# Two-block graph attention stack with normalisation, residuals and top-16 attention

A Trainium2 kernel in raw Bass, and a series of changes to it. Each change is traced through the code, then its result is given.

Each batch passes through four stages, A to D: normalisation and projection, four-head attention, the second attention with its residual, and a last normalised attention that keeps the 16 largest weights per row. `run` staggers the stages by `LAG`, so one step works on four consecutive batches; the first four and last three steps are unrolled and the rest run in a `Fori` of two steps. Sync issues the loads, PE does transposes and matmuls, ACT the exponentials and most PSUM copies, DVE the scores and reductions, and Pool the normalisation, the masks of stage D and the output stores. Buffers that live across stages have two slots chosen by `k % 2`, and the eight PSUM banks are shared in the order listed in `USERS`. Counting semaphores order the engines: most often a wait at `count()` means this batch's producer is done, and `count(1)` or `count(2)` means an earlier batch's reader is done.

## The inputs

The reference program's inputs, by name, type and shape:

~~~text
x: float32 [32, 256, 256]
adj: int32 [32, 256, 256]
L0_gnn_W1: float32 [256, 512]
L0_gnn_att_src1: float32 [4, 128]
L0_gnn_att_dst1: float32 [4, 128]
L0_gnn_b1: float32 [512]
L0_gnn_W2: float32 [512, 256]
L0_gnn_att_src2: float32 [1, 256]
L0_gnn_att_dst2: float32 [1, 256]
L0_gnn_b2: float32 [256]
L1_gnn_W: float32 [256, 256]
L1_gnn_a: float32 [512, 1]
~~~

## The kernel

This version passes the check below.

~~~python
from contextlib import ExitStack
import concourse.bass as bass
from concourse import mybir
ALU = mybir.AluOpType
ACT = mybir.ActivationFunctionType
F32 = mybir.dt.float32
F32R = mybir.dt.float32r
BF16 = mybir.dt.bfloat16
I32 = mybir.dt.int32
P = 128
NEG = -9.0e15
SLOPE = 0.2
EPS = 1e-5
LOWEST = -3.0e38
STAGES = "ABCD"
LAG = {"A": 0, "B": 1, "C": 2, "D": 3}
class Batch:
    def __init__(self, j, k):
        self.j, self.k = j, k
    @property
    def slot(self):
        return self.k % 2
    @property
    def index(self):
        return self.k if self.j is None else self.j * 2 + self.k
    def count(self, before=0):
        return self.k + 1 - before if self.j is None else self.j * 2 + (self.k + 1 - before)
    def dma_count(self, before=0):
        n = (self.k - before) // 2 + 1
        return 16 * n if self.j is None else self.j * 16 + 16 * n
def wait(eng, sem, value):
    if isinstance(value, int) and value <= 0:
        return
    eng.wait_ge(sem, value)
def settle(eng, passed):
    eng.sem_inc(passed)
def gat_stack(nc, x, adj, w1, att_src1, att_dst1, b1, w2, att_src2, att_dst2, b2, w3, a3, out):
    NB, N, D = x.shape
    H, F = att_src1.shape
    NC = N // P
    KC = D // P
    D2 = w2.shape[1]
    D3 = w3.shape[1]
    TOP = 16
    LAST = NB - 1
    assert NC == 2 and KC == 2 and F == P and H == 4 and D2 == D3 == D == N == 2 * P and NB % 2 == 0
    with ExitStack() as ctx:
        def sb(name, shape, dt=F32):
            return ctx.enter_context(nc.sbuf_tensor(name, shape, dt))
        def sem(name):
            return ctx.enter_context(nc.semaphore(name))
        ident = sb("ident", [P, P])
        ident_bf = sb("ident_bf", [P, P], BF16)
        off_diag = sb("off_diag", [P, NC, N], BF16)
        minus_half = sb("minus_half", [P, NC])
        w1_sb = sb("w1_sb", [P, KC, H * F])
        w2_sb = sb("w2_sb", [P, H, D2 + 2])
        w3_sb = sb("w3_sb", [P, KC, D3 + 2])
        wab1 = sb("wab1", [P, KC, 2 * H])
        att1 = sb("att1", [P, 2, H * F])
        att2 = sb("att2", [P, 2, D2])
        att3 = sb("att3", [P, 2, D3])
        b1_col = sb("b1_col", [P, H])
        b1_less1 = sb("b1_less1", [P, H])
        b2_row = sb("b2_row", [P, D2])
        prod = sb("prod", [P, D2])
        x_a = sb("x_a", [P, 2, NC, D])
        adj_a = sb("adj_a", [P, 2, NC, N], I32)
        bn_a = sb("bn_a", [P, NC, 6])
        mv_a = sb("mv_a", [P, NC, 2])
        nmean_a = sb("nmean_a", [P, NC])
        veps_a = sb("veps_a", [P, NC])
        rstd_a = sb("rstd_a", [P, NC])
        xn_a = sb("xn_a", [P, NC, D])
        hT_a = sb("hT_a", [P, KC, N])
        neg_a = sb("neg_a", [P, NC, N], BF16)
        negT = sb("negT", [P, 2, NC, N], BF16)
        parts_a = sb("parts_a", [P, NC, 2, P])
        terms_a = sb("terms_a", [P, 2, 2, N], F32R)
        xl = sb("xl", [P, 2, NC, H * F])
        e_b = sb("e_b", [P, 2, H, N])
        l_b = sb("l_b", [P, 2, H, N])
        max_b = sb("max_b", [P, 2, H])
        nmax_b = sb("nmax_b", [P, 2, H])
        nlk_b = sb("nlk_b", [P, 2, H])
        p_b = sb("p_b", [P, NC, H, N])
        pn_b = sb("pn_b", [P, NC, H, N])
        sum_b = sb("sum_b", [P, NC, H])
        inv_b = sb("inv_b", [P, NC, H])
        pT_b = sb("pT_b", [P, 2, NC, N])
        u_b = sb("u_b", [P, H, N])
        r_b = sb("r_b", [P, H, N])
        h1T = sb("h1T", [P, 2, H, N])
        x_c = sb("x_c", [P, 2, NC, D])
        xb_c = sb("xb_c", [P, NC, D])
        xl2 = sb("xl2", [P, NC, D2 + 2])
        parts_c = sb("parts_c", [P, NC, 2, P])
        terms_c = sb("terms_c", [P, 2, N], F32R)
        e_c = sb("e_c", [P, NC, N])
        l_c = sb("l_c", [P, NC, N])
        max_c = sb("max_c", [P, NC])
        nmax_c = sb("nmax_c", [P, NC])
        nlk_c = sb("nlk_c", [P, NC])
        p_c = sb("p_c", [P, NC, N])
        sum_c = sb("sum_c", [P, NC])
        inv_c = sb("inv_c", [P, NC])
        pT_c = sb("pT_c", [P, NC, N])
        y = sb("y", [P, 2, NC, D])
        adj_d = sb("adj_d", [P, 2, NC, N], I32)
        bn_d = sb("bn_d", [P, NC, 6])
        mv_d = sb("mv_d", [P, NC, 2])
        nmean_d = sb("nmean_d", [P, NC])
        veps_d = sb("veps_d", [P, NC])
        rstd_d = sb("rstd_d", [P, NC])
        xn_d = sb("xn_d", [P, NC, D])
        hT_d = sb("hT_d", [P, KC, N])
        neg_d = sb("neg_d", [P, NC, N], BF16)
        wh = sb("wh", [P, NC, D3 + 2])
        parts_d = sb("parts_d", [P, NC, 2, P])
        terms_d = sb("terms_d", [P, 2, N], F32R)
        e_d = sb("e_d", [P, NC, N])
        l_d = sb("l_d", [P, NC, N])
        max_d = sb("max_d", [P, NC])
        nmax_d = sb("nmax_d", [P, NC])
        nlk_d = sb("nlk_d", [P, NC])
        p_d = sb("p_d", [P, NC, N])
        sum_d = sb("sum_d", [P, NC])
        inv_d = sb("inv_d", [P, NC])
        top_d = sb("top_d", [P, NC, TOP])
        rest_d = sb("rest_d", [P, NC, N])
        kept_d = sb("kept_d", [P, NC, N])
        pT_d = sb("pT_d", [P, NC, N])
        u_d = sb("u_d", [P, NC, D3])
        r_d = sb("r_d", [P, NC, D3])
        elu_d = sb("elu_d", [P, NC, D3])
        yless1 = sb("yless1", [P, NC, D])
        out_sb = sb("out_sb", [P, NC, D])
        bank_x = [ctx.enter_context(nc.psum_tensor(f"bank_x{i}", [P, 512], F32)) for i in range(2)]
        bank_t = ctx.enter_context(nc.psum_tensor("bank_t", [P, 2, 512], F32))
        bank_p = [ctx.enter_context(nc.psum_tensor(f"bank_p{i}", [P, 512], F32)) for i in range(2)]
        bank_o = [ctx.enter_context(nc.psum_tensor(f"bank_o{i}", [P, 512], F32)) for i in range(2)]
        in_consts = sem("in_consts")
        in_x_a = [sem(f"in_x_a{i}") for i in range(2)]
        in_adj_a = [sem(f"in_adj_a{i}") for i in range(2)]
        in_x_c = [sem(f"in_x_c{i}") for i in range(2)]
        in_adj_d = [sem(f"in_adj_d{i}") for i in range(2)]
        stored = sem("stored")
        id_zero, id_done, od_done, half_done = sem("id_zero"), sem("id_done"), sem("od_done"), sem("half_done")
        idbf_done, parts_zero, parts_done = sem("idbf_done"), sem("parts_zero"), sem("parts_done")
        weights_done = sem("weights_done")
        dve_passed, pool_passed = sem("dve_passed"), sem("pool_passed")
        bn_a_done, mv_a_done, stats_a, rstd_a_done = sem("bn_a_done"), sem("mv_a_done"), sem("stats_a"), sem("rstd_a_done")
        xn_a_done, xnT_a_done, hT_a_done = sem("xn_a_done"), sem("xnT_a_done"), sem("hT_a_done")
        neg_a_done, negT_a_done, negT_done = sem("neg_a_done"), sem("negT_a_done"), sem("negT_done")
        ab_done, hi_a_done, parts_a_done, termsT_a_done, terms_a_done = (
            sem("ab_done"), sem("hi_a_done"), sem("parts_a_done"), sem("termsT_a_done"), sem("terms_a_done"))
        xl_mm = [sem(f"xl_mm{i}") for i in range(NC)]
        xl_done = [sem(f"xl_done{i}") for i in range(NC)]
        t_b_half = [sem(f"t_b_half{i}") for i in range(NC)]
        t_b_done = [sem(f"t_b_done{i}") for i in range(NC)]
        e_b_done = [sem(f"e_b_done{i}") for i in range(NC)]
        nmax_b_done = [sem(f"nmax_b_done{i}") for i in range(NC)]
        nlk_b_done = [sem(f"nlk_b_done{i}") for i in range(NC)]
        l_b_done = [sem(f"l_b_done{i}") for i in range(NC)]
        p_b_done = [sem(f"p_b_done{i}") for i in range(NC)]
        inv_b_done = [sem(f"inv_b_done{i}") for i in range(NC)]
        pn_b_done = [sem(f"pn_b_done{i}") for i in range(NC)]
        pT_b_mm = [sem(f"pT_b_mm{i}") for i in range(H)]
        pT_b_done = [sem(f"pT_b_done{i}") for i in range(H)]
        o_b_head = [sem(f"o_b_head{i}") for i in range(H)]
        o_b_done = [o_b_head[1], o_b_head[3]]
        u_b_done = [sem(f"u_b_done{i}") for i in range(2)]
        r_b_done = [sem(f"r_b_done{i}") for i in range(2)]
        h1_done = [sem(f"h1_done{i}") for i in range(2)]
        xb_done = sem("xb_done")
        xl2_mm = [sem(f"xl2_mm{i}") for i in range(NC)]
        xl2_done = [sem(f"xl2_done{i}") for i in range(NC)]
        hi_c_done, parts_c_done, termsT_c_done, terms_c_done = sem("hi_c_done"), sem("parts_c_done"), sem("termsT_c_done"), sem("terms_c_done")
        t_c_done, e_c_done, nmax_c_done, nlk_c_done, l_c_done, p_c_done = (
            sem("t_c_done"), sem("e_c_done"), sem("nmax_c_done"), sem("nlk_c_done"), sem("l_c_done"), sem("p_c_done"))
        inv_c_done, pT_c_mm, pT_c_done, o_c_done, y_done = (
            sem("inv_c_done"), sem("pT_c_mm"), sem("pT_c_done"), sem("o_c_done"), sem("y_done"))
        bn_d_done, mv_d_done, stats_d, rstd_d_done = sem("bn_d_done"), sem("mv_d_done"), sem("stats_d"), sem("rstd_d_done")
        xn_d_done, xnT_d_done, hT_d_done, neg_d_done = sem("xn_d_done"), sem("xnT_d_done"), sem("hT_d_done"), sem("neg_d_done")
        wh_mm = [sem(f"wh_mm{i}") for i in range(NC)]
        wh_done = [sem(f"wh_done{i}") for i in range(NC)]
        hi_d_done, parts_d_done, termsT_d_done, terms_d_done = sem("hi_d_done"), sem("parts_d_done"), sem("termsT_d_done"), sem("terms_d_done")
        t_d_done, e_d_done, nmax_d_done, nlk_d_done, l_d_done, p_d_done = (
            sem("t_d_done"), sem("e_d_done"), sem("nmax_d_done"), sem("nlk_d_done"), sem("l_d_done"), sem("p_d_done"))
        top8_done, rest_done, top16_done, kept_done = sem("top8_done"), sem("rest_done"), sem("top16_done"), sem("kept_done")
        inv_d_done, pT_d_mm, pT_d_done, o_d_done = sem("inv_d_done"), sem("pT_d_mm"), sem("pT_d_done"), sem("o_d_done")
        u_d_done, r_d_done, elu_done, yless1_done, out_done = sem("u_d_done"), sem("r_d_done"), sem("elu_done"), sem("yless1_done"), sem("out_done")
        USERS = {
            "x0": [("C", xl2_done[0]), ("D", wh_done[0]), ("A", xl_done[0])],
            "x1": [("C", xl2_done[1]), ("D", wh_done[1]), ("A", xl_done[1])],
            "t0": [("B", e_b_done[0]), ("B", e_b_done[1]), ("C", e_c_done)],
            "t1": [("B", e_b_done[0]), ("B", e_b_done[1]), ("D", e_d_done)],
            "p0": [("D", hT_d_done), ("D", terms_d_done), ("A", negT_done),
                   ("B", pT_b_done[0]), ("B", pT_b_done[2]), ("C", pT_c_done)],
            "p1": [("C", terms_c_done), ("A", hT_a_done), ("A", terms_a_done),
                   ("B", pT_b_done[1]), ("B", pT_b_done[3]), ("D", pT_d_done)],
            "o0": [("B", r_b_done[0]), ("C", y_done)],
            "o1": [("A", parts_a_done), ("B", r_b_done[1]), ("D", r_d_done)],
        }
        def bank_free(eng, step, bank, me):
            users = USERS[bank]
            at = [s for _, s in users].index(me)
            whole = all(step[g] for g in STAGES) and step["s"].j is not None
            for n in [(at - 1) % len(users)] if whole else range(len(users)):
                stage, read = users[n]
                before = 0 if n < at else 1
                b = Batch(step["s"].j, step["s"].k - LAG[stage])
                value = b.count(before)
                if isinstance(value, int):
                    value = min(value, NB)
                wait(eng, read, value)
        def run(eng, program):
            def step(j, s):
                on = {g: Batch(j, s - LAG[g]) if j is not None or 0 <= s - LAG[g] <= LAST else None
                      for g in STAGES}
                on["s"] = Batch(j, s)
                program(eng, on)
            first = LAG["D"] + 1
            for s in range(first):
                step(None, s)
            with eng.Fori(0, (NB - first) // 2) as j:
                step(j, first)
                step(j, first + 1)
            for s in range(NB, NB + LAG["D"]):
                step(None, s)
        block = ctx.enter_context(nc.Block())
        def rows(a, b):
            return a[b.index, :, :].rearrange("(c p) d -> p c d", p=P)
        def sync_step(sp, on):
            a, c, d = on["A"], on["C"], on["D"]
            if a:
                wait(sp, xn_a_done, a.count(2))
                sp.dma_start(x_a[:, a.slot], rows(x, a)).then_inc(in_x_a[a.slot], 16)
                wait(sp, neg_a_done, a.count(2))
                sp.dma_start(adj_a[:, a.slot], rows(adj, a)).then_inc(in_adj_a[a.slot], 16)
            if c:
                wait(sp, xb_done, c.count(2))
                sp.dma_start(x_c[:, c.slot], rows(x, c)).then_inc(in_x_c[c.slot], 16)
            if d:
                wait(sp, neg_d_done, d.count(1))
                sp.dma_start(adj_d[:, d.slot], rows(adj, d)).then_inc(in_adj_d[d.slot], 16)
        @block.sync
        def _(sp):
            sp.dma_start(w1_sb[:], w1.rearrange("(k p) n -> p k n", p=P)).then_inc(in_consts, 16)
            sp.dma_start(w2_sb[:, :, 0:D2], w2.rearrange("(k p) n -> p k n", p=P)).then_inc(in_consts, 16)
            sp.dma_start(w3_sb[:, :, 0:D3], w3.rearrange("(k p) n -> p k n", p=P)).then_inc(in_consts, 16)
            for n, v in enumerate((att_src1, att_dst1)):
                sp.dma_start(att1[:, n, :], v.rearrange("(o h) f -> o (h f)", o=1).to_broadcast([P, H * F])).then_inc(in_consts, 16)
            for n, v in enumerate((att_src2, att_dst2)):
                sp.dma_start(att2[:, n, :], v.to_broadcast([P, D2])).then_inc(in_consts, 16)
            for n, half in enumerate((1, 0)):
                sp.dma_start(att3[:, n, :], a3[half * D3:(half + 1) * D3, :].rearrange("d o -> o d").to_broadcast([P, D3])).then_inc(in_consts, 16)
            sp.dma_start(b2_row[:], b2.rearrange("(o d) -> o d", o=1).to_broadcast([P, D2])).then_inc(in_consts, 16)
            with nc.allow_non_contiguous_dma(reason="512 values, once"):
                sp.dma_start(b1_col[:], b1.rearrange("(h p) -> p h", p=P)).then_inc(in_consts, 16)
            run(sp, sync_step)
        CONSTS = 16 * 11
        def pool_step(pool, on):
            a, b, c, d = (on[g] for g in STAGES)
            def rstd(bt, stats, veps, rstd, done, nmean, xin, xn, xn_done, xn_read):
                pool.wait_ge(stats, bt.count())
                wait(pool, xn_done, bt.count(1))
                nc.gpsimd.tensor_tensor(rstd[:], veps[:], minus_half[:], ALU.pow).then_inc(done, 1)
                pool.wait_ge(done, bt.count())
                wait(pool, xn_read, bt.count(1))
                settle(pool, pool_passed)
                for n in range(NC):
                    last = nc.gpsimd.tensor_scalar(xn[:, n, :], xin[:, bt.slot, n, :], nmean[:, n:n + 1],
                                                   rstd[:, n:n + 1], ALU.add, ALU.mult)
                last.then_inc(xn_done, 1)
            def norm(n):
                pool.wait_ge(inv_b_done[n], b.count())
                wait(pool, pT_b_mm[H - 1], b.count(1))
                settle(pool, pool_passed)
                for h in range(H):
                    last = nc.gpsimd.tensor_scalar(pn_b[:, n, h, :], p_b[:, n, h, :], inv_b[:, n, h:h + 1], 1.0,
                                                   ALU.mult, ALU.mult)
                last.then_inc(pn_b_done[n], 1)
            if d:
                rstd(d, stats_d, veps_d, rstd_d, rstd_d_done, nmean_d, y, xn_d, xn_d_done, xnT_d_done)
                pool.wait_ge(in_adj_d[d.slot], d.dma_count())
                wait(pool, e_d_done, d.count(1))
                settle(pool, pool_passed)
                nc.gpsimd.tensor_scalar(neg_d[:], adj_d[:, d.slot], 0.0, NEG, ALU.is_le, ALU.mult).then_inc(neg_d_done, 1)
            if a:
                pool.wait_ge(in_x_a[a.slot], a.dma_count())
                rstd(a, stats_a, veps_a, rstd_a, rstd_a_done, nmean_a, x_a, xn_a, xn_a_done, xnT_a_done)
            if b:
                norm(0)
            if c:
                pool.wait_ge(in_x_c[c.slot], c.dma_count())
                wait(pool, y_done, c.count(1))
                for n in range(NC):
                    last = nc.gpsimd.tensor_tensor(xb_c[:, n, :], x_c[:, c.slot, n, :], b2_row[:], ALU.add)
                last.then_inc(xb_done, 1)
            if b:
                norm(1)
            if d:
                wait(pool, out_done, d.count(1))
                settle(pool, pool_passed)
                nc.gpsimd.tensor_scalar(yless1[:], y[:, d.slot], -1.0, 1.0, ALU.add, ALU.mult).then_inc(yless1_done, 1)
                pool.wait_ge(yless1_done, d.count())
                pool.wait_ge(elu_done, d.count())
                wait(pool, stored, d.count(1) * 16)
                nc.gpsimd.tensor_tensor(out_sb[:], elu_d[:], yless1[:], ALU.add).then_inc(out_done, 1)
                pool.wait_ge(out_done, d.count())
                pool.dma_start(rows(out, d), out_sb[:]).then_inc(stored, 16)
        @block.gpsimd
        def _(pool):
            nc.gpsimd.memset(ident[:], 0.0)
            nc.gpsimd.memset(ident_bf[:], 0.0)
            nc.gpsimd.memset(minus_half[:], -0.5).then_inc(half_done, 1)
            nc.gpsimd.memset(off_diag[:], 1.0).then_inc(id_zero, 1)
            pool.wait_ge(id_zero, 1)
            for m in (ident, ident_bf):
                last = nc.gpsimd.affine_select(out=m[:], in_=m[:], compare_op=ALU.not_equal, fill=1.0, base=0,
                                               pattern=[[-1, P]], channel_multiplier=1)
            last.then_inc(id_done, 1)
            nc.gpsimd.affine_select(out=off_diag[:], in_=off_diag[:], compare_op=ALU.not_equal, fill=0.0, base=0,
                                    pattern=[[P, NC], [-1, N]], channel_multiplier=1).then_inc(od_done, 1)
            pool.wait_ge(half_done, 1)
            pool.wait_ge(in_consts, CONSTS)
            run(pool, pool_step)
            pool.wait_ge(stored, 16 * NB)
        def act_step(act, on):
            a, b, c, d = (on[g] for g in STAGES)
            def exps(n):
                act.wait_ge(l_b_done[n], b.count())
                wait(act, pn_b_done[n], b.count(1))
                for h in range(H):
                    last = nc.scalar.activation(p_b[:, n, h, :], l_b[:, n, h, :], ACT.Exp, bias=nlk_b[:, n, h:h + 1],
                                                accum_out=sum_b[:, n, h:h + 1])
                last.then_inc(p_b_done[n], 1)
            if c:
                for n in range(NC):
                    act.wait_ge(xl2_mm[n], c.count())
                    wait(act, o_c_done, c.count(1))
                    wait(act, parts_c_done, c.count(1))
                    nc.scalar.activation(xl2[:, n, :], bank_x[n][:, 0:D2 + 2], ACT.Copy).then_inc(xl2_done[n], 1)
            if b:
                exps(0)
            if d:
                act.wait_ge(xnT_d_done, d.count())
                wait(act, wh_mm[1], d.count(1))
                nc.scalar.activation(hT_d[:].rearrange("p k n -> p (k n)"), bank_p[0][:], ACT.Relu).then_inc(hT_d_done, 1)
            if c:
                act.wait_ge(termsT_c_done, c.count())
                wait(act, t_c_done, c.count(1))
                nc.scalar.activation(terms_c[:].rearrange("p g n -> p (g n)"), bank_p[1][:], ACT.Copy).then_inc(terms_c_done, 1)
            if d:
                for n in range(NC):
                    act.wait_ge(wh_mm[n], d.count())
                    wait(act, o_d_done, d.count(1))
                    wait(act, parts_d_done, d.count(1))
                    nc.scalar.activation(wh[:, n, :], bank_x[n][:, 0:D3 + 2], ACT.Copy).then_inc(wh_done[n], 1)
            if b:
                exps(1)
            if d:
                act.wait_ge(termsT_d_done, d.count())
                wait(act, t_d_done, d.count(1))
                nc.scalar.activation(terms_d[:].rearrange("p g n -> p (g n)"), bank_p[0][:], ACT.Copy).then_inc(terms_d_done, 1)
            if a:
                act.wait_ge(xnT_a_done, a.count())
                wait(act, xl_mm[1], a.count(1))
                nc.scalar.activation(hT_a[:].rearrange("p k n -> p (k n)"), bank_p[1][:], ACT.Relu).then_inc(hT_a_done, 1)
            if c:
                act.wait_ge(l_c_done, c.count())
                wait(act, pT_c_mm, c.count(1))
                for n in range(NC):
                    last = nc.scalar.activation(p_c[:, n, :], l_c[:, n, :], ACT.Exp, bias=nlk_c[:, n:n + 1],
                                                accum_out=sum_c[:, n:n + 1])
                last.then_inc(p_c_done, 1)
            if d:
                act.wait_ge(l_d_done, d.count())
                wait(act, kept_done, d.count(1))
                for n in range(NC):
                    last = nc.scalar.activation(p_d[:, n, :], l_d[:, n, :], ACT.Exp, bias=nlk_d[:, n:n + 1],
                                                accum_out=sum_d[:, n:n + 1])
                last.then_inc(p_d_done, 1)
            if a:
                for n in range(NC):
                    act.wait_ge(xl_mm[n], a.count())
                    wait(act, o_b_done[1], a.count(2))
                    nc.scalar.activation(xl[:, a.slot, n, :], bank_x[n][:], ACT.Copy).then_inc(xl_done[n], 1)
                act.wait_ge(termsT_a_done, a.count())
                wait(act, t_b_done[1], a.count(2))
                nc.scalar.activation(terms_a[:, a.slot].rearrange("p g n -> p (g n)"), bank_p[1][:], ACT.Copy).then_inc(terms_a_done, 1)
            if b:
                for h in range(H):
                    act.wait_ge(pT_b_mm[h], b.count())
                    wait(act, o_b_head[(h - 2) % H], b.count(0 if h >= 2 else 1))
                    nc.scalar.activation(pT_b[:, h % 2].rearrange("p k n -> p (k n)"), bank_p[h % 2][:], ACT.Copy).then_inc(pT_b_done[h], 1)
                for g in range(2):
                    act.wait_ge(o_b_done[g], b.count())
                    wait(act, h1_done[g], b.count(1))
                    for h in (2 * g, 2 * g + 1):
                        last = nc.scalar.activation(u_b[:, h, :], bank_o[g][:, (h % 2) * N:(h % 2 + 1) * N], ACT.Exp,
                                                    bias=b1_col[:, h:h + 1])
                    last.then_inc(u_b_done[g], 1)
            if c:
                act.wait_ge(pT_c_mm, c.count())
                wait(act, o_c_done, c.count(1))
                nc.scalar.activation(pT_c[:].rearrange("p k n -> p (k n)"), bank_p[0][:], ACT.Copy).then_inc(pT_c_done, 1)
            if d:
                act.wait_ge(pT_d_mm, d.count())
                wait(act, o_d_done, d.count(1))
                nc.scalar.activation(pT_d[:].rearrange("p k n -> p (k n)"), bank_p[1][:], ACT.Copy).then_inc(pT_d_done, 1)
                act.wait_ge(o_d_done, d.count())
                act.wait_ge(inv_d_done, d.count())
                wait(act, elu_done, d.count(1))
                for n in range(NC):
                    last = nc.scalar.activation(u_d[:, n, :], bank_o[1][:, n * D3:(n + 1) * D3], ACT.Exp,
                                                scale=inv_d[:, n:n + 1])
                last.then_inc(u_d_done, 1)
        @block.scalar
        def _(act):
            act.wait_ge(in_consts, CONSTS)
            run(act, act_step)
        def dve_step(dve, on):
            a, b, c, d = (on[g] for g in STAGES)
            def bn(bt, xin, bn_t, mv, done):
                wait(dve, done, bt.count(1))
                for n in range(NC):
                    last = nc.vector.bn_stats(bn_t[:, n, :], xin[:, bt.slot, n, :])
                last.then_inc(done, 1)
            def aggr(bt, bn_t, mv, bn_done, done):
                dve.wait_ge(bn_done, bt.count())
                settle(dve, dve_passed)
                for n in range(NC):
                    last = nc.vector.bn_aggr(mv[:, n, :], bn_t[:, n, :])
                last.then_inc(done, 1)
            def stats(bt, mv, nmean, veps, mv_done, done, xn_done):
                dve.wait_ge(mv_done, bt.count())
                wait(dve, xn_done, bt.count(1))
                nc.vector.tensor_scalar(nmean[:], mv[:, :, 0], -1.0, None, ALU.mult)
                nc.vector.tensor_scalar(veps[:], mv[:, :, 1], EPS, None, ALU.add).then_inc(done, 1)
            def parts(bt, dst, col, row, hi_done, done, free, nh):
                wait(dve, free, bt.count(1))
                g = dst[:].rearrange("p c g (h r) -> p c g h r", r=32)
                for v, k, r in ((col, 0, 0), (row, 1, 2)):
                    last = nc.vector.tensor_copy(g[:, :, k, 0:nh, r].bitcast(F32R), v)
                last.then_inc(hi_done, 1)
                dve.wait_ge(hi_done, bt.count())
                for v, k, r in ((col, 0, 0), (row, 1, 2)):
                    last = nc.vector.tensor_tensor(g[:, :, k, 0:nh, r + 1].bitcast(F32R), v, g[:, :, k, 0:nh, r], ALU.subtract)
                last.then_inc(done, 1)
            def ttr(n):
                dve.wait_ge(t_b_done[n], b.count())
                wait(dve, l_b_done[n], b.count(1))
                settle(dve, dve_passed)
                for h in range(H):
                    last = nc.vector.tensor_tensor_reduce(
                        e_b[:, n, h, :], bank_t[:, h % 2, (h // 2) * N:(h // 2 + 1) * N], negT[:, b.slot, n, :],
                        1.0, LOWEST, ALU.add, ALU.max, max_b[:, n, h:h + 1])
                last.then_inc(e_b_done[n], 1)
            def nmax(n):
                dve.wait_ge(e_b_done[n], b.count())
                nc.vector.tensor_scalar(nmax_b[:, n, :], max_b[:, n, :], -1.0, None, ALU.mult).then_inc(nmax_b_done[n], 1)
            def leaky(n):
                wait(dve, p_b_done[n], b.count(1))
                nc.vector.scalar_tensor_tensor(l_b[:, n], e_b[:, n], SLOPE, e_b[:, n], ALU.mult, ALU.max)
                dve.wait_ge(nmax_b_done[n], b.count())
                nc.vector.scalar_tensor_tensor(nlk_b[:, n, :], max_b[:, n, :], -SLOPE, nmax_b[:, n, :], ALU.mult,
                                               ALU.min).then_inc(l_b_done[n], 1)
            def recip(n):
                dve.wait_ge(p_b_done[n], b.count())
                wait(dve, pn_b_done[n], b.count(1))
                nc.vector.reciprocal(inv_b[:, n, :], sum_b[:, n, :]).then_inc(inv_b_done[n], 1)
            def scores(bt, bank, mask, e_t, mx, nmx, nlk, l_t, t_done, e_done, nmax_done, l_done, p_done):
                dve.wait_ge(t_done, bt.count())
                wait(dve, l_done, bt.count(1))
                settle(dve, dve_passed)
                for n in range(NC):
                    last = nc.vector.tensor_tensor_reduce(e_t[:, n, :], bank_t[:, bank, n * N:(n + 1) * N], mask[:, n, :],
                                                          1.0, LOWEST, ALU.add, ALU.max, mx[:, n:n + 1])
                last.then_inc(e_done, 1)
                dve.wait_ge(e_done, bt.count())
                nc.vector.tensor_scalar(nmx[:], mx[:], -1.0, None, ALU.mult).then_inc(nmax_done, 1)
                wait(dve, p_done, bt.count(1))
                nc.vector.scalar_tensor_tensor(l_t[:], e_t[:], SLOPE, e_t[:], ALU.mult, ALU.max)
                dve.wait_ge(nmax_done, bt.count())
                nc.vector.scalar_tensor_tensor(nlk[:], mx[:], -SLOPE, nmx[:], ALU.mult, ALU.min).then_inc(l_done, 1)
            def elu_b(g):
                dve.wait_ge(u_b_done[g], b.count())
                wait(dve, h1_done[g], b.count(1))
                for h in (2 * g, 2 * g + 1):
                    last = nc.vector.tensor_scalar(r_b[:, h, :], bank_o[g][:, (h % 2) * N:(h % 2 + 1) * N],
                                                   b1_less1[:, h:h + 1], -1.0, ALU.add, ALU.max)
                last.then_inc(r_b_done[g], 1)
                dve.wait_ge(r_b_done[g], b.count())
                wait(dve, xl2_mm[1], b.count(2))
                nc.vector.scalar_tensor_tensor(h1T[:, b.slot, 2 * g:2 * g + 2, :], u_b[:, 2 * g:2 * g + 2, :], 1.0,
                                               r_b[:, 2 * g:2 * g + 2, :], ALU.min, ALU.add).then_inc(h1_done[g], 1)
            if d:
                dve.wait_ge(y_done, d.count())
                bn(d, y, bn_d, mv_d, bn_d_done)
            if b:
                dve.wait_ge(negT_done, b.count())
                ttr(0)
            if d:
                aggr(d, bn_d, mv_d, bn_d_done, mv_d_done)
            if b:
                nmax(0)
            if d:
                stats(d, mv_d, nmean_d, veps_d, mv_d_done, stats_d, xn_d_done)
            if b:
                leaky(0)
            if c:
                dve.wait_ge(xl2_done[1], c.count())
                parts(c, parts_c, xl2[:, :, D2:D2 + 1], xl2[:, :, D2 + 1:D2 + 2], hi_c_done, parts_c_done, termsT_c_done, 1)
            if b:
                ttr(1)
                nmax(1)
                leaky(1)
            if a:
                dve.wait_ge(in_x_a[a.slot], a.dma_count())
                bn(a, x_a, bn_a, mv_a, bn_a_done)
                dve.wait_ge(in_adj_a[a.slot], a.dma_count())
                wait(dve, negT_a_done, a.count(1))
                nc.vector.tensor_scalar(neg_a[:], adj_a[:, a.slot], 0.0, NEG, ALU.is_le, ALU.mult).then_inc(neg_a_done, 1)
                aggr(a, bn_a, mv_a, bn_a_done, mv_a_done)
                stats(a, mv_a, nmean_a, veps_a, mv_a_done, stats_a, xn_a_done)
            if b:
                recip(0)
            if d:
                dve.wait_ge(wh_done[1], d.count())
                parts(d, parts_d, wh[:, :, D3:D3 + 1], wh[:, :, D3 + 1:D3 + 2], hi_d_done, parts_d_done, termsT_d_done, 1)
            if c:
                scores(c, 0, negT[:, c.slot], e_c, max_c, nmax_c, nlk_c, l_c, t_c_done, e_c_done, nmax_c_done, l_c_done, p_c_done)
            if b:
                recip(1)
            if d:
                dve.wait_ge(neg_d_done, d.count())
                scores(d, 1, neg_d, e_d, max_d, nmax_d, nlk_d, l_d, t_d_done, e_d_done, nmax_d_done, l_d_done, p_d_done)
            if a:
                dve.wait_ge(ab_done, a.count())
                ab = bank_o[1][:, 0:NC * 2 * H].rearrange("p (c g h) -> p c g h", c=NC, g=2)
                parts(a, parts_a, ab[:, :, 0, :], ab[:, :, 1, :], hi_a_done, parts_a_done, termsT_a_done, H)
                dve.wait_ge(negT_a_done, a.count())
                nc.vector.tensor_tensor(negT[:, a.slot].rearrange("p c n -> p (c n)"), bank_p[0][:].bitcast(BF16)[:, 0:NC * N],
                                        off_diag[:].rearrange("p c n -> p (c n)"), ALU.mult).then_inc(negT_done, 1)
            if d:
                dve.wait_ge(p_d_done, d.count())
                wait(dve, kept_done, d.count(1))
                settle(dve, dve_passed)
                for n in range(NC):
                    last = nc.vector.max(top_d[:, n, 0:8], p_d[:, n, :])
                last.then_inc(top8_done, 1)
                dve.wait_ge(top8_done, d.count())
                settle(dve, dve_passed)
                for n in range(NC):
                    last = nc.vector.match_replace(rest_d[:, n, :], top_d[:, n, 0:8], p_d[:, n, :], -1.0)
                last.then_inc(rest_done, 1)
                dve.wait_ge(rest_done, d.count())
                settle(dve, dve_passed)
                for n in range(NC):
                    last = nc.vector.max(top_d[:, n, 8:16], rest_d[:, n, :])
                last.then_inc(top16_done, 1)
                nc.vector.reciprocal(inv_d[:], sum_d[:]).then_inc(inv_d_done, 1)
                dve.wait_ge(top16_done, d.count())
                wait(dve, pT_d_mm, d.count(1))
                for n in range(NC):
                    last = nc.vector.scalar_tensor_tensor(kept_d[:, n, :], p_d[:, n, :], top_d[:, n, TOP - 1:TOP],
                                                          p_d[:, n, :], ALU.is_ge, ALU.mult)
                last.then_inc(kept_done, 1)
            if b:
                elu_b(0)
            if c:
                dve.wait_ge(p_c_done, c.count())
                nc.vector.reciprocal(inv_c[:], sum_c[:]).then_inc(inv_c_done, 1)
            if b:
                elu_b(1)
            if c:
                dve.wait_ge(o_c_done, c.count())
                dve.wait_ge(inv_c_done, c.count())
                dve.wait_ge(xb_done, c.count())
                wait(dve, yless1_done, c.count(2))
                for n in range(NC):
                    last = nc.vector.scalar_tensor_tensor(y[:, c.slot, n, :], bank_o[0][:, n * D2:(n + 1) * D2],
                                                          inv_c[:, n:n + 1], xb_c[:, n, :], ALU.mult, ALU.add)
                last.then_inc(y_done, 1)
            if d:
                dve.wait_ge(u_d_done, d.count())
                for n in range(NC):
                    last = nc.vector.tensor_scalar(r_d[:, n, :], bank_o[1][:, n * D3:(n + 1) * D3], inv_d[:, n:n + 1],
                                                   0.0, ALU.mult, ALU.max)
                last.then_inc(r_d_done, 1)
                dve.wait_ge(r_d_done, d.count())
                wait(dve, out_done, d.count(1))
                nc.vector.scalar_tensor_tensor(elu_d[:], u_d[:], 1.0, r_d[:], ALU.min, ALU.add).then_inc(elu_done, 1)
        @block.vector
        def _(dve):
            for t in (parts_a, parts_c, parts_d):
                last = nc.vector.memset(t[:], 0.0)
            last.then_inc(parts_zero, 1)
            dve.wait_ge(parts_zero, 1)
            for t in (parts_a, parts_c, parts_d):
                g = t[:].rearrange("p c g (h r) -> p c g h r", r=32)
                for k, r in ((0, 2), (0, 3), (1, 0), (1, 1)):
                    last = nc.vector.memset(g[:, :, k, :, r], 1.0)
            last.then_inc(parts_done, 1)
            dve.wait_ge(in_consts, CONSTS)
            n = 0
            def column(dst, w, att):
                nonlocal n
                nc.vector.tensor_tensor_reduce(prod[:, 0:w.shape[1]], w, att, 1.0, 0.0, ALU.mult, ALU.add,
                                               dst).then_inc(weights_done, 1)
                n += 1
                dve.wait_ge(weights_done, n)
            for k in range(KC):
                for g in range(2):
                    for h in range(H):
                        column(wab1[:, k, g * H + h:g * H + h + 1], w1_sb[:, k, h * F:(h + 1) * F], att1[:, g, h * F:(h + 1) * F])
                    column(w3_sb[:, k, D3 + g:D3 + g + 1], w3_sb[:, k, 0:D3], att3[:, g, :])
            for k in range(H):
                for g in range(2):
                    column(w2_sb[:, k, D2 + g:D2 + g + 1], w2_sb[:, k, 0:D2], att2[:, g, :])
            nc.vector.tensor_scalar(b1_less1[:], b1_col[:], -1.0, None, ALU.add).then_inc(weights_done, 1)
            dve.wait_ge(weights_done, n + 1)
            dve.wait_ge(od_done, 1)
            run(dve, dve_step)
        COLUMNS = KC * 2 * (H + 1) + H * 2 + 1
        def pe_step(pe, on):
            a, b, c, d = (on[g] for g in STAGES)
            def turn(dst, src, identity=ident):
                for k in range(2):
                    for n in range(2):
                        last = nc.tensor.transpose(dst[:, k, n * P:(n + 1) * P], src[:, n, k * P:(k + 1) * P], identity[:])
                return last
            def terms(bt, bank, me, src, ready, done):
                pe.wait_ge(ready, bt.count())
                bank_free(pe, on, f"p{bank}", me)
                dst = bank_p[bank][:].rearrange("p (g n) -> p g n", g=2)
                for n in range(NC):
                    for g in range(2):
                        last = nc.tensor.transpose(dst[:, g, n * P:(n + 1) * P], src[:, n, g, :], ident[:])
                last.then_inc(done, 1)
            def project(bt, lhsT, rhs, width, me, mm):
                for n in range(NC):
                    bank_free(pe, on, f"x{n}", me[n])
                    K = rhs.shape[1]
                    for k in range(K):
                        last = nc.tensor.matmul(bank_x[n][:, 0:width], lhsT[:, k, n * P:(n + 1) * P], rhs[:, k, :],
                                                start=(k == 0), stop=(k == K - 1))
                    last.then_inc(mm[n], 1)
            def t_b(n):
                if n == 0:
                    pe.wait_ge(terms_a_done, b.count())
                for g in range(2):
                    bank_free(pe, on, f"t{g}", e_b_done[n])
                for h in range(H):
                    if h == 2:
                        last.then_inc(t_b_half[n], 1)
                        pe.wait_ge(t_b_half[n], b.count())
                    r = slice(32 * h, 32 * h + 4)
                    last = nc.tensor.matmul(bank_t[:, h % 2, (h // 2) * N:(h // 2 + 1) * N],
                                            terms_a[r, b.slot, 1, n * P:(n + 1) * P], terms_a[r, b.slot, 0, :],
                                            start=True, stop=True)
                last.then_inc(t_b_done[n], 1)
            def t_one(bt, g, me, src, ready, done):
                pe.wait_ge(ready, bt.count())
                bank_free(pe, on, f"t{g}", me)
                for n in range(NC):
                    last = nc.tensor.matmul(bank_t[:, g, n * N:(n + 1) * N], src[0:4, 1, n * P:(n + 1) * P],
                                            src[0:4, 0, :], start=True, stop=True)
                last.then_inc(done, 1)
            def attend(bt, bank, me, pT, feats, ready, done):
                pe.wait_ge(ready, bt.count())
                bank_free(pe, on, f"o{bank}", me)
                for n in range(NC):
                    for k in range(NC):
                        last = nc.tensor.matmul(bank_o[bank][:, n * N:(n + 1) * N], pT[:, k, n * P:(n + 1) * P],
                                                feats[:, k, 0:D2], start=(k == 0), stop=(k == NC - 1))
                last.then_inc(done, 1)
            if c:
                pe.wait_ge(h1_done[1], c.count())
                project(c, h1T[:, c.slot], w2_sb, D2 + 2, xl2_done, xl2_mm)
            if b:
                t_b(0)
            if d:
                pe.wait_ge(xn_d_done, d.count())
                bank_free(pe, on, "p0", hT_d_done)
                turn(bank_p[0][:].rearrange("p (k n) -> p k n", k=KC), xn_d).then_inc(xnT_d_done, 1)
            if c:
                terms(c, 1, terms_c_done, parts_c, parts_c_done, termsT_c_done)
            if d:
                pe.wait_ge(hT_d_done, d.count())
                project(d, hT_d, w3_sb, D3 + 2, wh_done, wh_mm)
            if b:
                t_b(1)
            if c:
                t_one(c, 0, e_c_done, terms_c, terms_c_done, t_c_done)
            if d:
                terms(d, 0, terms_d_done, parts_d, parts_d_done, termsT_d_done)
            if a:
                pe.wait_ge(xn_a_done, a.count())
                bank_free(pe, on, "p1", hT_a_done)
                turn(bank_p[1][:].rearrange("p (k n) -> p k n", k=KC), xn_a).then_inc(xnT_a_done, 1)
                pe.wait_ge(neg_a_done, a.count())
            if d:
                t_one(d, 1, e_d_done, terms_d, terms_d_done, t_d_done)
            if a:
                bank_free(pe, on, "p0", negT_done)
                turn(bank_p[0][:].bitcast(BF16)[:, 0:NC * N].rearrange("p (k n) -> p k n", k=NC), neg_a,
                     ident_bf).then_inc(negT_a_done, 1)
                pe.wait_ge(hT_a_done, a.count())
                bank_free(pe, on, "o1", parts_a_done)
                for n in range(NC):
                    for k in range(KC):
                        last = nc.tensor.matmul(bank_o[1][:, n * 2 * H:(n + 1) * 2 * H], hT_a[:, k, n * P:(n + 1) * P],
                                                wab1[:, k, :], start=(k == 0), stop=(k == KC - 1))
                last.then_inc(ab_done, 1)
                project(a, hT_a, w1_sb, H * F, xl_done, xl_mm)
                terms(a, 1, terms_a_done, parts_a, parts_a_done, termsT_a_done)
            if b:
                for n in range(NC):
                    pe.wait_ge(pn_b_done[n], b.count())
                    pe.wait_ge(xl_done[n], b.count())
                for h in range(H + 1):
                    if h < H:
                        bank_free(pe, on, f"p{h % 2}", pT_b_done[h])
                        turn(bank_p[h % 2][:].rearrange("p (k n) -> p k n", k=NC), pn_b[:, :, h, :]).then_inc(pT_b_mm[h], 1)
                    if h >= 1:
                        q = h - 1
                        if q % 2 == 0:
                            bank_free(pe, on, f"o{q // 2}", r_b_done[q // 2])
                        pe.wait_ge(pT_b_done[q], b.count())
                        for k in range(NC):
                            last = nc.tensor.matmul(bank_o[q // 2][:, (q % 2) * N:(q % 2 + 1) * N],
                                                    xl[:, b.slot, k, q * F:(q + 1) * F], pT_b[:, q % 2, k, :],
                                                    start=(k == 0), stop=(k == NC - 1))
                        last.then_inc(o_b_head[q], 1)
            if c:
                pe.wait_ge(p_c_done, c.count())
                bank_free(pe, on, "p0", pT_c_done)
                turn(bank_p[0][:].rearrange("p (k n) -> p k n", k=NC), p_c).then_inc(pT_c_mm, 1)
            if d:
                pe.wait_ge(kept_done, d.count())
                bank_free(pe, on, "p1", pT_d_done)
                turn(bank_p[1][:].rearrange("p (k n) -> p k n", k=NC), kept_d).then_inc(pT_d_mm, 1)
            if c:
                attend(c, 0, y_done, pT_c, xl2, pT_c_done, o_c_done)
            if d:
                attend(d, 1, r_d_done, pT_d, wh, pT_d_done, o_d_done)
        @block.tensor
        def _(pe):
            pe.wait_ge(id_done, 1)
            pe.wait_ge(parts_done, 1)
            pe.wait_ge(in_consts, CONSTS)
            pe.wait_ge(weights_done, COLUMNS)
            run(pe, pe_step)
_INS = ["x", "adj", "L0_gnn_W1", "L0_gnn_att_src1", "L0_gnn_att_dst1", "L0_gnn_b1", "L0_gnn_W2",
        "L0_gnn_att_src2", "L0_gnn_att_dst2", "L0_gnn_b2", "L1_gnn_W", "L1_gnn_a"]
def kernel(**inputs):
    import numpy as _np
    import concourse.bacc as _bacc
    from concourse import mybir as _mybir
    from concourse.bass_utils import run_bass_kernel_spmd as _run
    nc = _bacc.Bacc("TRN2", target_bir_lowering=False, num_devices=1)
    arrays, args = {}, []
    for name in _INS:
        a = _np.ascontiguousarray(inputs[name])
        arrays[f"in_{name}"] = a
        args.append(nc.dram_tensor(f"in_{name}", a.shape, _mybir.dt.from_np(a.dtype), kind="ExternalInput").ap())
    shape = inputs["x"].shape
    args.append(nc.dram_tensor("out_x", shape, _mybir.dt.float32, kind="ExternalOutput").ap())
    gat_stack(nc, *args)
    r = _run(nc, [arrays], core_ids=[0])
    return r.results[0]["out_x"]
~~~

## The check

Each version is built for the chip and then run in the instruction-level simulator with its race detector on. The run must end, and the outputs must be finite and agree with the reference within bounds. A version can fail by a data race (a PSUM bank conflict among them), a semaphore race, a deadlock, NaN or inf, wrong values, a read of memory that it has not written, or a refusal by the build. The simulator fills memory that was never written with NaN and refuses most reads of bytes that still belong to an earlier tile.

## Change 1, to the kernel above

~~~diff
--- before.py
+++ after.py
@@ -242,7 +242,7 @@
                 wait(sp, xb_done, c.count(2))
                 sp.dma_start(x_c[:, c.slot], rows(x, c)).then_inc(in_x_c[c.slot], 16)
             if d:
-                wait(sp, neg_d_done, d.count(1))
+                wait(sp, neg_d_done, d.count(2))
                 sp.dma_start(adj_d[:, d.slot], rows(adj, d)).then_inc(in_adj_d[d.slot], 16)
         @block.sync
         def _(sp):
~~~

The load of `adj_d` on the sync queue now waits for `neg_d_done` at `d.count(2)` instead of `d.count(1)`. Two things are to be checked: whether the batch counted by `d.count(2)` is the last reader of the `adj_d` slot being overwritten, and whether each `in_adj_d` semaphore has at most one load in flight, so that Pool's wait at `d.dma_count()` proves its own batch landed.

`adj_d` has two slots and batch k uses slot `k % 2`, so the load for batch k overwrites the rows of batch k - 2. Pool reads them in the `nc.gpsimd.tensor_scalar` that writes `neg_d[:]` and increments `neg_d_done`. `d.count(2)` is k - 1, the count after batches 0 to k - 2. Batch k - 1 cannot stand in for k - 2: its mask waits for `e_d_done` at `d.count(1)`, and DVE gives that increment only after `dve.wait_ge(neg_d_done, d.count())` for batch k - 2. For the first two batches the value is -1 or 0, and both slots are fresh. The last reader is covered.

Each load adds 16 to its slot's `in_adj_d`. The mask of batch k - 2 began after Pool's wait for its own load, so that load has landed when load k is issued. Load k - 1 may still be in flight, but on the other semaphore. `d.dma_count()` is 16 * (k // 2 + 1), every load of the slot through batch k, so meeting it needs all 16 increments of Pool's own load.

Verdict: it passes the check.

Result: the version passed the check.

## Change 2, to the kernel above

~~~diff
--- before.py
+++ after.py
@@ -474,7 +474,7 @@
             def scores(bt, bank, mask, e_t, mx, nmx, nlk, l_t, t_done, e_done, nmax_done, l_done, p_done):
                 dve.wait_ge(t_done, bt.count())
                 wait(dve, l_done, bt.count(1))
-                settle(dve, dve_passed)
+                settle(dve, parts_done)
                 for n in range(NC):
                     last = nc.vector.tensor_tensor_reduce(e_t[:, n, :], bank_t[:, bank, n * N:(n + 1) * N], mask[:, n, :],
                                                           1.0, LOWEST, ALU.add, ALU.max, mx[:, n:n + 1])
@@ -547,7 +547,7 @@
             if d:
                 dve.wait_ge(p_d_done, d.count())
                 wait(dve, kept_done, d.count(1))
-                settle(dve, dve_passed)
+                settle(dve, parts_done)
                 for n in range(NC):
                     last = nc.vector.max(top_d[:, n, 0:8], p_d[:, n, :])
                 last.then_inc(top8_done, 1)
~~~

The `settle` calls in `scores` and before the first `nc.vector.max` now increment `parts_done` instead of `dve_passed`. Two things are to be checked: whether `pe.wait_ge(parts_done, 1)` can be met only after the memsets of `parts_a`, `parts_c` and `parts_d` have finished, and whether the instructions after each changed `settle` still start only once the waits before it have passed.

`parts_done` gets its first increment from the last of the memsets to 1.0, which follow `dve.wait_ge(parts_zero, 1)`. In `scores` the changed `settle` stands behind `dve.wait_ge(t_done, bt.count())`, at least 1. `t_c_done` and `t_d_done` are incremented by matmuls in `t_one`, and PE enters `run(pe, pe_step)` only after `pe.wait_ge(parts_done, 1)`. The other changed `settle` stands behind `p_d_done`; ACT gives that after `l_d_done`, which `scores` produces after its wait on `t_d_done`. Every added increment therefore happens after PE's wait has passed, so only the memsets can meet it.

`settle` is `eng.sem_inc(passed)`, one instruction in DVE's stream whichever semaphore it names. In `scores` the waits on `t_done` and `l_done` are before it and `nc.vector.tensor_tensor_reduce` after it. Before the first `nc.vector.max` the waits are on `p_d_done` and `kept_done`. DVE reaches the reads of `bank_t` and `p_d` only with those waits passed. `parts_done` ends at 1 + 3 * NB, and `dve_passed` is only ever an argument of `settle`.

Verdict: it passes the check.

Result: the version passed the check.

## Change 3, on top of change 1

~~~diff
--- before.py
+++ after.py
@@ -134,7 +134,7 @@
         r_d = sb("r_d", [P, NC, D3])
         elu_d = sb("elu_d", [P, NC, D3])
         yless1 = sb("yless1", [P, NC, D])
-        out_sb = sb("out_sb", [P, NC, D])
+        out_sb = sb("out_sb", [P, 2, NC, D])
         bank_x = [ctx.enter_context(nc.psum_tensor(f"bank_x{i}", [P, 512], F32)) for i in range(2)]
         bank_t = ctx.enter_context(nc.psum_tensor("bank_t", [P, 2, 512], F32))
         bank_p = [ctx.enter_context(nc.psum_tensor(f"bank_p{i}", [P, 512], F32)) for i in range(2)]
@@ -144,7 +144,7 @@
         in_adj_a = [sem(f"in_adj_a{i}") for i in range(2)]
         in_x_c = [sem(f"in_x_c{i}") for i in range(2)]
         in_adj_d = [sem(f"in_adj_d{i}") for i in range(2)]
-        stored = sem("stored")
+        stored = [sem(f"stored{i}") for i in range(2)]
         id_zero, id_done, od_done, half_done = sem("id_zero"), sem("id_done"), sem("od_done"), sem("half_done")
         idbf_done, parts_zero, parts_done = sem("idbf_done"), sem("parts_zero"), sem("parts_done")
         weights_done = sem("weights_done")
@@ -306,10 +306,11 @@
                 nc.gpsimd.tensor_scalar(yless1[:], y[:, d.slot], -1.0, 1.0, ALU.add, ALU.mult).then_inc(yless1_done, 1)
                 pool.wait_ge(yless1_done, d.count())
                 pool.wait_ge(elu_done, d.count())
-                wait(pool, stored, d.count(1) * 16)
-                nc.gpsimd.tensor_tensor(out_sb[:], elu_d[:], yless1[:], ALU.add).then_inc(out_done, 1)
+                if not (d.j is None and d.k < 2):
+                    pool.wait_ge(stored[d.slot], d.dma_count(2))
+                nc.gpsimd.tensor_tensor(out_sb[:, d.slot], elu_d[:], yless1[:], ALU.add).then_inc(out_done, 1)
                 pool.wait_ge(out_done, d.count())
-                pool.dma_start(rows(out, d), out_sb[:]).then_inc(stored, 16)
+                pool.dma_start(rows(out, d), out_sb[:, d.slot]).then_inc(stored[d.slot], 16)
         @block.gpsimd
         def _(pool):
             nc.gpsimd.memset(ident[:], 0.0)
@@ -326,7 +327,8 @@
             pool.wait_ge(half_done, 1)
             pool.wait_ge(in_consts, CONSTS)
             run(pool, pool_step)
-            pool.wait_ge(stored, 16 * NB)
+            for slot in range(2):
+                pool.wait_ge(stored[slot], 16 * NB // 2)
         def act_step(act, on):
             a, b, c, d = (on[g] for g in STAGES)
             def exps(n):
~~~

`out_sb` gets two slots, and `stored` becomes one semaphore per slot. Two things are to be checked: whether `d.dma_count(2)` on `stored[d.slot]` covers the last store from that `out_sb` slot in the unrolled steps and in the `Fori` body, and whether the two closing waits at `16 * NB // 2` together cover every store.

Batch k writes `out_sb[:, k % 2]` on Pool and stores it from there, so the last store from that slot is batch k - 2's, and k // 2 stores of 16 went before on `stored[k % 2]`. Unrolled, `d.dma_count(2)` is 16 * ((k - 2) // 2 + 1) = 16 * (k // 2). In the `Fori` body stage D has `k` 1 and 2. Batch 2j + 1 waits for 16 * j, and slot 1 has had batches 1, 3, up to 2j - 1. Batch 2j + 2 waits for 16 * (j + 1), and slot 0 has had 0, 2, up to 2j. The skipped wait belongs to batch 0, whose slot is fresh. Each wait names every earlier store of its slot, so one store at most is in flight per semaphore.

The assert makes `NB` even, so each slot makes NB / 2 stores and its semaphore ends at 16 * NB / 2, the value of `16 * NB // 2`. Two closing waits cover all NB stores. Each store follows `pool.wait_ge(out_done, d.count())`, so it reads a finished slot.

Verdict: it passes the check.

Result: the version passed the check.

## Change 4, on top of change 3

~~~diff
--- before.py
+++ after.py
@@ -554,12 +554,12 @@
                     last = nc.vector.max(top_d[:, n, 0:8], p_d[:, n, :])
                 last.then_inc(top8_done, 1)
                 dve.wait_ge(top8_done, d.count())
-                settle(dve, dve_passed)
+                settle(dve, parts_done)
                 for n in range(NC):
                     last = nc.vector.match_replace(rest_d[:, n, :], top_d[:, n, 0:8], p_d[:, n, :], -1.0)
                 last.then_inc(rest_done, 1)
                 dve.wait_ge(rest_done, d.count())
-                settle(dve, dve_passed)
+                settle(dve, parts_done)
                 for n in range(NC):
                     last = nc.vector.max(top_d[:, n, 8:16], rest_d[:, n, :])
                 last.then_inc(top16_done, 1)
@@ -656,11 +656,8 @@
                 for g in range(2):
                     bank_free(pe, on, f"t{g}", e_b_done[n])
                 for h in range(H):
-                    if h == 2:
-                        last.then_inc(t_b_half[n], 1)
-                        pe.wait_ge(t_b_half[n], b.count())
                     r = slice(32 * h, 32 * h + 4)
-                    last = nc.tensor.matmul(bank_t[:, h % 2, (h // 2) * N:(h // 2 + 1) * N],
+                    last = nc.tensor.matmul(bank_t[:, h // 2, (h % 2) * N:(h % 2 + 1) * N],
                                             terms_a[r, b.slot, 1, n * P:(n + 1) * P], terms_a[r, b.slot, 0, :],
                                             start=True, stop=True)
                 last.then_inc(t_b_done[n], 1)
~~~

Two `settle` calls around `match_replace` now increment `parts_done`, and `t_b` drops its `t_b_half` wait and places heads in `bank_t` by `h // 2` and `h % 2`. Two things are to be checked: whether matmuls on different row groups of `terms_a` never write one bank of `bank_t` at once, and whether `ttr` reads each head where `t_b` writes it.

`r = slice(32 * h, 32 * h + 4)` puts head 0's operands at partitions 0 to 3 of `terms_a` and head 1's at 32 to 35, two different row groups of the PE array. Both matmuls now have `h // 2` = 0: head 0 writes `bank_t[:, 0, 0:256]` and head 1 `bank_t[:, 0, 256:512]`. `bank_t` is `[P, 2, 512]` in fp32, so these are the two halves of one 2 KiB bank, on all 128 partitions. The loop issues them back to back with no wait between. The Trainium skill, "PSUM — Partial Sum Buffer", says that different row tiles cannot access one bank at the same time and that software must order them; disjoint columns do not help. The first `t_b(0)` therefore collides in `bank_t`, on a chip as well.

`ttr` still reads head 1 at `bank_t[:, 1, 0:256]`, where `t_b` now writes head 2, and head 2 at `bank_t[:, 0, 256:512]`, which holds head 1. That second fault would swap two heads, but `ttr` waits for `t_b_done[n]`, after the colliding matmuls have been issued.

Verdict: it fails with a data race.

Result: the version failed with a data race.

~~~text
PsumBankConflict: PSUM bank conflict (core 0): PE WRITE(bank_t) and the earlier PE WRITE(bank_t) both use PSUM bank 2, partitions 0-31, and nothing orders them: the earlier instruction is PE instruction #21 and engine PE is only synchronized with PE instructions through #20. PSUM collision: two Tensor Engine matmuls from different row tiles (stationary operands at SBUF partitions 0 and 32, tiling mode 32x128) write the same PSUM bank quadrant (partitions 0-127 and 0-127) without ordering. The PE array runs different row tiles of one tiling mode concurrently; on trn2 this is NRT error 1004 (PSUM_COLLISION) at 4 or more fp32 columns per matmul and silently wrong sums at 1-2 columns. Order the two with a semaphore wait, or put them on different banks. (neuron-cc's scheduler fences such pairs, in a pass concourse does not run; Tile serializes the accesses to each PSUM bank.)
[cut]
~~~

## Change 5, on top of change 2

~~~diff
--- before.py
+++ after.py
@@ -430,7 +430,7 @@
                 last.then_inc(done, 1)
             def aggr(bt, bn_t, mv, bn_done, done):
                 dve.wait_ge(bn_done, bt.count())
-                settle(dve, dve_passed)
+                settle(dve, parts_done)
                 for n in range(NC):
                     last = nc.vector.bn_aggr(mv[:, n, :], bn_t[:, n, :])
                 last.then_inc(done, 1)
@@ -452,10 +452,10 @@
             def ttr(n):
                 dve.wait_ge(t_b_done[n], b.count())
                 wait(dve, l_b_done[n], b.count(1))
-                settle(dve, dve_passed)
+                settle(dve, parts_done)
                 for h in range(H):
                     last = nc.vector.tensor_tensor_reduce(
-                        e_b[:, n, h, :], bank_t[:, h % 2, (h // 2) * N:(h // 2 + 1) * N], negT[:, b.slot, n, :],
+                        e_b[:, n, h, :], bank_t[:, h // 2, (h % 2) * N:(h % 2 + 1) * N], negT[:, b.slot, n, :],
                         1.0, LOWEST, ALU.add, ALU.max, max_b[:, n, h:h + 1])
                 last.then_inc(e_b_done[n], 1)
             def nmax(n):
@@ -474,7 +474,7 @@
             def scores(bt, bank, mask, e_t, mx, nmx, nlk, l_t, t_done, e_done, nmax_done, l_done, p_done):
                 dve.wait_ge(t_done, bt.count())
                 wait(dve, l_done, bt.count(1))
-                settle(dve, parts_done)
+                settle(dve, dve_passed)
                 for n in range(NC):
                     last = nc.vector.tensor_tensor_reduce(e_t[:, n, :], bank_t[:, bank, n * N:(n + 1) * N], mask[:, n, :],
                                                           1.0, LOWEST, ALU.add, ALU.max, mx[:, n:n + 1])
@@ -547,7 +547,7 @@
             if d:
                 dve.wait_ge(p_d_done, d.count())
                 wait(dve, kept_done, d.count(1))
-                settle(dve, parts_done)
+                settle(dve, dve_passed)
                 for n in range(NC):
                     last = nc.vector.max(top_d[:, n, 0:8], p_d[:, n, :])
                 last.then_inc(top8_done, 1)
~~~

The `parts_done` increments move from `scores` and the first `nc.vector.max` to `aggr` and `ttr`, and `ttr` indexes `bank_t` by `h // 2` and `h % 2`. Two things are to be checked: whether `ttr` reads each head where `t_b` writes it, and whether `pe.wait_ge(parts_done, 1)` can be met only after the memsets of `parts_a`, `parts_c` and `parts_d` have finished.

`t_b` writes head h at `bank_t[:, h % 2, (h // 2) * N:(h // 2 + 1) * N]`: head 1 in bank 1, columns 0 to 255, and head 2 in bank 0, columns 256 to 511. `ttr` now takes head 1 from bank 0, columns 256 to 511, and head 2 from bank 1, columns 0 to 255. Heads 0 and 3 match; 1 and 2 are exchanged. All four regions are written before `t_b_done[n]`, so the reads are ordered and finite. But `e_b[:, n, 1, :]` holds head 2's scores, and `p_b`, `pn_b` and `pT_b` carry them on to `xl[:, b.slot, k, q * F:(q + 1) * F]` with q = 1. Features of one head are weighted by another's attention.

`parts_done` gets its first increment from the memsets. The `settle` in `aggr` stands behind `dve.wait_ge(weights_done, n + 1)` and `bn_done`, both met by DVE instructions issued after the memsets on a strict FIFO queue; the one in `ttr` stands behind `t_b_done`, which PE gives after its own wait. That place holds, so the kernel ends, with `h1T` and then `out` computed from exchanged heads.

Verdict: it gives wrong values.

Result: the version gave wrong values.

~~~text
output 0 (32, 256, 256): relative error 5.885e-02 (under 2e-2 is asked for); farthest at (28, 171, 194): -1.1601264476776123 for -1.9203710556030273
~~~
